# A change to a kernel

A Trainium2 kernel in raw Bass. Each change is traced through the code before it is run; then its result is given, and at the end why.

## The inputs

From the reference program:

~~~python
kernel_name = 'mk_early_fusion_d1_tok_img512_r4_ea23ac'
~~~

The reference program's inputs, by name, type and shape:

~~~text
x: float32 [32, 3, 224, 224]
txt: float32 [32, 77, 128]
L0_tok_w: float32 [128, 768]
L0_tok_b: float32 [128]
L0_attn_w_qkv: float32 [384, 128]
L0_attn_b_qkv: float32 [384]
L0_attn_w_pre: float32 [8, 8]
L0_attn_w_post: float32 [8, 8]
L0_attn_w_out: float32 [128, 128]
L0_attn_b_out: float32 [128]
L0_ffn_Wg: float32 [128, 8]
L0_ffn_W1: float32 [8, 128, 512]
L0_ffn_b1: float32 [8, 512]
L0_ffn_W2: float32 [8, 512, 128]
L0_ffn_b2: float32 [8, 128]
L0_ffn_ln_g: float32 [128]
L0_ffn_ln_b: float32 [128]
L0_ffn_out_g: float32 [128]
L0_ffn_out_b: float32 [128]
~~~

## The kernel

This version passes the check below. Parts that the changes do not touch are left out, as marked.

~~~python
import numpy as np
import concourse.bass as bass
from concourse import mybir
from contextlib import ExitStack
B, C, IMG, P16 = 32, 3, 224, 16
HP = IMG // P16
TXT, D, NH, DH = 77, 128, 8, 16
NE, FH = 8, 512
NPATCH = HP * HP
N = NPATCH + TXT
R = NPATCH // 2
NT = 3
NV = N + N % 2
NP = NT * R
FULL = N // 128
RT = N - FULL * 128
NR = 2
HR = NH // NR
RM = HR * RT
MQ = FULL * 128
NU = NH + 1
# ... lines 22 to 28 left out
TT = 256
# ... lines 30 to 34 left out
EB = 4
# ... lines 36 to 58 left out
def early_fusion_kernel(nc, x, txt, w_tok, w_qkvr, small_in, w1, b2, w2, rope, tail, tiota,
# ... lines 60 to 62 left out
    ALU, ACT, AX = mybir.AluOpType, mybir.ActivationFunctionType, mybir.AxisListType
    ctx = ExitStack()
    with ctx:
        def sb(name, shape, dt=f32):
            return ctx.enter_context(nc.sbuf_tensor(name, shape, dt))
# ... lines 68 to 70 left out
        part, at = {}, 0
        for name, (rows_, shape) in SMALL.items():
            size = int(np.prod(shape))
            part[name] = small[0:rows_, at:at + size]
# ... lines 75 to 77 left out
            at += size
        (bqk, bv, wpre, wpostc, wpost, wout, bout, btok, wgate, lng, lnb, outg, outb, idn, b1c, iot, cst, trf, own,
         fold) = (part[name] for name in SMALL)
        wtok = sb("wtok", [KP, QP, D])
# ... lines 82 to 88 stand in the diff
        w2s = sb("w2s", [128, NE * FC * D])
        b2hl = sb("b2hl", [128, NE * D], f32r)
        cosT = sb("cosT", [D, 2, NP])
# ... lines 92 to 94 left out
        one3 = sb("one3", [R, NT])
# ... lines 96 to 107 left out
        hold = sb("hold", [R, 4])
# ... lines 109 to 112 left out
        xnT = sb("xnT", [D, NP])
        xnR = sb("xnR", [D, HR, RT])
        rc = sb("rc", [D, 2, NP])
        rsn = sb("rsn", [D, 2, NP])
        qT = sb("qT", [D, 2, NP])
        kT = sb("kT", [D, NP])
        QR = 4
        at = 0
        khi, klo = (rounded_[:, i * 2 * NP:(i + 1) * 2 * NP].rearrange("p (u n) -> p u n", u=2) for i in range(2))
# ... lines 122 to 129 stand in the diff
        nmax = sb("nmax", [128, NU, 2])
        esum = sb("esum", [128, NU, 2])
        rsum = sb("rsum", [128, NU, 2])
        E = sb("E", [128, EB, 2, NW])
        ER = sb("ER", [RM, 2, NW])
        EK = sb("EK", [128, NR, 2, HR, RT])
        EO = sb("EO", [RM, 2, NR, HR, RT])
        AT = sb("AT", [128, NH, FULL, N])
        ATR = sb("ATR", [RM, NR, N])
        bvs = sb("bvs", [D, 2])
        oT = sb("oT", [D, NP])
        H1 = sb("H1", [R, NT, D])
        mv2 = sb("mv2", [R, NT, 2])
        nr2 = sb("nr2", [R, 2, NT])
        kept = sb("kept", [R, B, 2, NT])
# ... lines 145 to 147 left out
        y2 = sb("y2", [R, NT, D])
# ... lines 149 to 159 left out
        mk = sb("mk", [R, 2, NT, NE])
        cm = sb("cm", [R, 2, NT, NE])
        ms = sb("ms", [R, NT, NE])
        msb = sb("msb", [R, NT, NE], bf16)
        dd = sb("dd", [R, NT, NE])
        tokb = sb("tokb", [R, NT, NE])
# ... lines 166 to 172 stand in the diff
        ntl = sb("ntl", [1, NE])
        cum = sb("cum", [1, NE])
        adr = sb("adr", [1, 3, NE])
# ... lines 176 to 188 left out
        def parts(buf, count, size, at=0):
# ... lines 190 to 199 left out
        PS = ctx.enter_context(nc.psum_tensor("PS", [128, 8, 512], f32))
        TB, ACC, MA, MB = 4, 5, 6, 7
        acc = PS[:, ACC, 0:N]
# ... lines 203 to 211 stand in the diff
        block = ctx.enter_context(nc.Block())
        def below(b, n):
            return isinstance(b, int) and b < n
# ... lines 215 to 218 left out
        def behind(i, u, lag, has):
            if u < lag:
                return (i - 1, u - lag + NU) if has["res"] else None
# ... lines 222 to 238 left out
        def slots(eng, total, stages, by_expert=()):
# ... lines 240 to 273 left out
        def _(sp):
# ... lines 275 to 292 left out
            def step(i, par, has):
                if has["load"]:
                    load(i + 2, par)
                if has["res"]:
                    sp.wait_ge(S["h1"], i)
# ... lines 298 to 302 left out
            sp.wait_ge(S["ends_ready"], 1)
            _, ends = nc.values_load_multi_w_load_instructions(basu[0:1, :], engines=[sp.engine], min_val=0,
                                                               max_val=DUMMY - TT)
            for row in [*ends, DUMMY]:
                sp.dma_start(routed[bass.ds(row, TT), :].rearrange("(h p) c -> p h c", h=TH),
                             tailt[:].unsqueeze(1).broadcast_to([128, TH, ROW])).then_inc(S["tails"], 16)
            sp.wait_ge(S["table_ready"], 1)
            sp.wait_ge(S["tails"], 16 * (NE + 1))
            sp.wait_ge(S["scat0"], 48 * B)
            sp.wait_ge(S["scat1"], 48 * B)
            def load_tile(t, u):
                row = sp.value_load(tab[0:1, 1, bass.ds(t, 1)], min_val=0, max_val=DUMMY)
                if not below(t, UP):
                    sp.wait_ge(S["xT_ps"], t - UP + 1)
                    sp.wait_ge(S["cols"], t - UP + 1)
# ... lines 318 to 322 left out
            sp.wait_ge(S["kept_h"], 16 * B)
            def load_image(k, p):
                if not below(k, UP):
                    sp.wait_ge(S["fin"], k - UP + 1)
                rows = results[bass.ds(k * N, N), :]
                sp.dma_start(res[p][:, 0:2], rows[0:NPATCH, :].rearrange("(t p) w -> p t w", t=2)
                             ).then_inc(S[f"in{p}"], 16)
                sp.dma_start(res[p][0:TXT, 2], rows[NPATCH:N, :]).then_inc(S[f"in{p}"], 16)
                sp.dma_start(H3[p], h1_dram[k].rearrange("p (t d) -> p t d", t=NT)).then_inc(S[f"in{p}"], 16)
            def store(k, p):
                sp.wait_ge(S["fin"], k + 1)
                sp.dma_start(out[k, 0:NPATCH, :].rearrange("(t p) d -> p t d", t=2), fin[p][:, 0:2, :]
                             ).then_inc(S[f"st{p}"], 16)
                sp.dma_start(out[k, NPATCH:N, :], fin[p][0:TXT, 2, :]).then_inc(S[f"st{p}"], 16)
            slots(sp, B, [(2, load_image), (-2, store)])
            for u in range(UP):
                sp.wait_ge(S[f"st{u}"], 8 * B)
        @block.gpsimd
        def _(pool):
# ... lines 342 to 360 left out
            g_.tensor_scalar(wpre[:], wpre[:], DH ** -0.5, None, ALU.mult).then_inc(S["setup_gpsimd"], 1)
            def carry_wait(c):
                return g_.tensor_tensor(holdp[:, c:c + 1], epsT[:, 0:1], epsT[:, 0:1], ALU.add)
            def norm1(b):
                pool.wait_ge(S["stats1"], b + 1)
                g_.tensor_tensor(rs1[:], mv1[:, :, 1], epsT[:], ALU.add).then_inc(S["rstd1_steps"], 1)
                pool.wait_ge(S["rstd1_steps"], b + 1)
                g_.tensor_tensor(rs1[:], rs1[:], mhalf[:], ALU.pow).then_inc(S["rstd1"], 1)
            def hb(b, par):
# ... lines 370 to 372 left out
                if not below(b, 2):
                    pool.wait_ge(S["h1"], b - 1)
                g_.tensor_tensor(HB[:, par], H0[:], bout[:].unsqueeze(1).broadcast_to([R, NT, D]),
                                 ALU.add).then_inc(S["hb"], 1)
            def rope_add(b, par, n):
                pool.wait_ge(S["rope"], 4 * b + 2 * n + 2)
                if n == 0:
                    if not below(b, 2):
                        pool.wait_ge(S["q_lo"], NH * (b - 1))
                        pool.wait_ge(S["qr"], b - 1)
                    dst = qT[:, par]
                else:
# ... lines 385 to 397 stand in the diff
                pool.wait_ge(S["recip"], NU * i + u + 1)
                r, h = (u - 1) // HR, (u - 1) % HR
                if h == 0 and not below(i, 1):
                    pool.wait_ge(S["probsT_ps"], rest_no(i - 1, r) + 1)
                g_.tensor_tensor(EK[:, r, :, h], E[:, (u - 1) % EB, :, MQ:N],
                                 rsum[:, u].unsqueeze(2).broadcast_to([128, 2, RT]), ALU.mult).then_inc(S["rest"], 1)
            def norm2(b):
                st = S["rstd2_steps"]
                pool.wait_ge(S["stats2"], b + 1)
                if not below(b, 1):
                    pool.wait_ge(S["xhat"], b)
                g_.tensor_tensor(tv2[:, 0], mv2[:, :, 1], epsT[:], ALU.add).then_inc(st, 1)
                pool.wait_ge(st, 6 * b + 1)
                g_.tensor_tensor(nr2[:, 0], tv2[:, 0], mhalf[:], ALU.pow).then_inc(st, 1)
                pool.wait_ge(st, 6 * b + 2)
                g_.tensor_tensor(nm2[:], mv2[:, :, 0], nr2[:, 0], ALU.mult)
                g_.tensor_tensor(tv2[:, 1], mv2[:, :, 1], nr2[:, 0], ALU.mult).then_inc(st, 1)
                pool.wait_ge(st, 6 * b + 3)
                g_.tensor_tensor(nr2[:, 1], nm2[:], mone[:], ALU.mult).then_inc(S["rstd2"], 1)
                g_.tensor_tensor(tv2[:, 2], tv2[:, 1], nr2[:, 0], ALU.mult).then_inc(st, 1)
                pool.wait_ge(st, 6 * b + 4)
# ... lines 419 to 424 stand in the diff
                g_.tensor_tensor(ed1[:], ed[:], one3[:], ALU.add).then_inc(st, 1)
                pool.wait_ge(st, 5 * j + 1)
                g_.tensor_tensor(cf[:, 0, :], ed1[:], mone[:], ALU.pow).then_inc(st, 1)
                pool.wait_ge(st, 5 * j + 2)
                g_.tensor_tensor(cf[:, 1, :], ed[:], cf[:, 0, :], ALU.mult).then_inc(st, 1)
            def both_masks(j):
                st = S["share_steps"]
                pool.wait_ge(S["masks"], j + 1)
                g_.tensor_tensor(msb[:], mk[:, 0], mk[:, 1], ALU.add).then_inc(S["both"], 1)
                g_.tensor_tensor(ms[:], mk[:, 0], mk[:, 1], ALU.add).then_inc(st, 1)
                pool.wait_ge(st, 5 * j + 4)
                g_.tensor_tensor(cm[:].rearrange("p k t e -> p (k t) e"), mk[:].rearrange("p k t e -> p (k t) e"),
                                 cf[:].rearrange("p k t -> p (k t)").unsqueeze(2).broadcast_to([R, 2 * NT, NE]),
                                 ALU.mult)
                g_.tensor_tensor(dd[:], ms[:], tokb[:], ALU.mult).then_inc(st, 1)
            def routed_columns(j, par):
                pool.wait_ge(S["share_steps"], 5 * j + 5)
                pool.wait_ge(S["xhat"], j + 1)
# ... lines 443 to 448 stand in the diff
                    pool.wait_ge(S["xhat"], j + 1)
                    carry_wait(par)
                for t in range(NT):
                    rows = R if t < 2 else TXT
                    g_.indirect_dma_start(
                        out=routed, out_offset=bass.IndirectOffsetOnAxis(ap=slu[0:rows, par, k, t:t + 1], axis=0),
                        in_=xr[0:rows, par, t, :], in_offset=None).then_inc(S[f"scat{par}"], 16)
# ... lines 456 to 460 left out
            hb(0, 0)
            def step(i, par, has):
                for u in range(NU):
# ... lines 464 to 469 stand in the diff
                        scatter(i - 3, 1 - par, 1)
                    if u == 3 and has["emb"]:
                        norm1(i + 1)
                    if u == 5 and has["res"]:
                        norm2(i - 1)
                    if u == 6:
                        if has["emb"]:
# ... lines 477 to 480 left out
                    if u == 7:
                        if has["emb"]:
                            rope_add(i + 1, 1 - par, 1)
                        if has["rout"]:
                            both_masks(i - 2)
                            routed_columns(i - 2, par)
# ... lines 487 to 492 stand in the diff
                if not below(t, UP):
                    pool.wait_ge(S["carried"], t - UP + 1)
                pool.wait_ge(S["out_sb"], t + 1)
                pool.wait_ge(S["place"], t + 1)
                carry_wait(2 + u).then_inc(S["carried"], 1)
                for h in range(TH):
                    g_.indirect_dma_start(
                        out=results.rearrange("n (k d) -> (n k) d", k=2),
                        out_offset=bass.IndirectOffsetOnAxis(ap=du[:, u, h, :], axis=0), in_=OT[:, u, h, :],
                        in_offset=None, bounds_check=2 * B * N - 1, oob_is_err=False).then_inc(S[f"out{u}"], 16)
            slots(pool, TILES, [(0, scatter_out)])
# ... lines 504 to 507 left out
            def norm3(k, p):
                pool.wait_ge(S["stats3"], k + 1)
                st = S["rstd3_steps"]
                g_.tensor_tensor(nm3[:, p], mv3[:, p, :, 0], mone[:], ALU.mult)
                g_.tensor_tensor(rs3[:, p], mv3[:, p, :, 1], epsT[:], ALU.add).then_inc(st, 1)
                pool.wait_ge(st, 2 * k + 1)
                g_.tensor_tensor(rs3[:, p], rs3[:, p], mhalf[:], ALU.pow).then_inc(st, 1)
                pool.wait_ge(st, 2 * k + 2)
                g_.tensor_tensor(nm3[:, p], nm3[:, p], rs3[:, p], ALU.mult).then_inc(S["rstd3"], 1)
            slots(pool, B, [(0, norm3), (0, residual3)])
        @block.scalar
        def _(act):
# ... lines 520 to 526 left out
            def q_hi(i, par, g):
                act.wait_ge(S["qk_sb"], 2 * i + 1)
                if below(i, 1) and g == 0:
                    act.wait_ge(S["setup_gpsimd"], 5)
                if g >= QR:
                    act.wait_ge(S["scores_ps"], NU * i + g - QR + 2)
                elif not below(i, 1):
# ... lines 534 to 544 stand in the diff
                    if below(i, 1):
                        act.wait_ge(S["setup_gpsimd"], 4)
                    else:
                        act.wait_ge(S["probsT_ps"], turn_no(i - 1, 0) + 1)
                        act.wait_ge(S["own"], i)
                elif u > EB or not below(i, 1):
                    old = (i, u - EB) if u > EB else (i - 1, u - EB + NH)
                    act.wait_ge(S["probsT_ps"], turn_no(*old) + 1)
                    act.wait_ge(S["rest"], NH * old[0] + old[1])
                for t in range(2):
                    rows, bank = (RM, ER[:, t, 0:N]) if u == 0 else (128, E[:, (u - 1) % EB, t, 0:N])
                    nc.scalar.activation(bank, PS[0:rows, 2 * ((par + u) % 2) + t, 0:N], ACT.Exp,
                                         bias=nmax[0:rows, u, t:t + 1], accum_out=esum[0:rows, u, t:t + 1]
                                         ).then_inc(S["exp"], 1)
            def scaled(i, u):
                act.wait_ge(S["recip"], NU * i + u + 1)
# ... lines 561 to 567 left out
                last.then_inc(S["probs_act"], 1)
            def probsT(i, u):
                act.wait_ge(S["probsT_ps"], turn_no(i, u) + 1)
                if u == 0:
                    if not below(i, 1):
                        act.wait_ge(S["av_ps"], NH * i)
                    nc.scalar.copy(AT[:, :, :, MQ:N].rearrange("p g c q -> p c g q"),
                                   PS[:, TB, 0:FULL * NH * RT].rearrange("p (c g q) -> p c g q", c=FULL, g=NH)
                                   ).then_inc(S["probsT_sb"], 1)
                else:
                    if not below(i, 1):
                        act.wait_ge(S["av_ps"], NH * (i - 1) + u)
                    nc.scalar.copy(AT[:, u - 1, :, 0:MQ], PS[:, TB, :].rearrange("p (c q) -> p c q", c=FULL)
                                   ).then_inc(S["probsT_sb"], 1)
            def restT(i, r):
                act.wait_ge(S["probsT_ps"], rest_no(i, r) + 1)
                if not below(i, 1):
                    act.wait_ge(S["av_rest"], NR * (i - 1) + r + 1)
                nc.scalar.copy(ATR[:, r, :], PS[0:RM, TB, 0:N]).then_inc(S["probsT_sb"], 1)
            def attn_out(i):
# ... lines 588 to 590 left out
                else:
                    act.wait_ge(S["proj_ps"], i)
                nc.scalar.copy(oT[:, 0:N], acc).then_inc(S["attn_sb"], 1)
            def normedT(b):
# ... lines 595 to 598 left out
                nc.scalar.copy(xnT[:], PS[:, MA, 0:NP]).then_inc(S["xnT_sb"], 1)
            def x2_T(j):
                act.wait_ge(S["x2T_ps"], j + 1)
                if not below(j, 1):
                    act.wait_ge(S["gate_ps"], j)
                nc.scalar.activation(x2T[:], PS[:, MB, 0:NP], ACT.Identity, bias=lnb[:, 0:1], scale=lng[:, 0:1]
                                     ).then_inc(S["x2T_sb"], 1)
            def k_hi(b, par):
                act.wait_ge(S["qk_sb"], 2 * b + 2)
                if not below(b, 2):
                    act.wait_ge(S["scores_ps"], NU * (b - 1))
                nc.scalar.copy(khi[:, par], kT[:]).then_inc(S["k_hi"], 1)
            def normed2(j):
                act.wait_ge(S["rstd2"], j + 1)
                if not below(j, 1):
                    act.wait_ge(S["xhat"], j)
                for t in range(NT):
                    last = nc.scalar.activation(y2[:, t, :], H1[:, t, :], ACT.Identity, bias=nr2[:, 1, t:t + 1],
                                                scale=nr2[:, 0, t:t + 1])
                last.then_inc(S["y2"], 1)
            def xhat(j, par):
                act.wait_ge(S["y2"], j + 1)
                act.wait_ge(S["rstd2_steps"], 6 * j + 6)
                if not below(j, 2):
                    act.wait_ge(S[f"scat{par}"], 48 * (j - par))
                for t in range(NT):
                    last = nc.scalar.activation(xr[:, par, t, 0:D], y2[:, t, :], ACT.Copy, scale=rr2[:, t:t + 1])
# ... lines 626 to 632 stand in the diff
                for u in range(NU):
                    if u == 8 and has["emb"]:
                        k_hi(i + 1, 1 - par)
# ... lines 636 to 642 left out
                    if lead and lead[1] > 0:
                        q_hi(lead[0], par if u + 3 < NU else 1 - par, lead[1] - 1)
                    if has["attn"]:
                        exps(i, par, u)
                    if head and head[1] in (HR, NH):
                        restT(head[0], head[1] // HR - 1)
                    if u == 0 and has["rout"]:
                        xhat(i - 2, par)
# ... lines 651 to 653 left out
                        attn_out(i - 1)
                    if u == 5 and has["rout"]:
                        act.wait_ge(S["logit_gap"], i - 1)
# ... lines 657 to 664 stand in the diff
            act.wait_ge(S["b1_kept"], 1)
            def rounded(t, u):
                act.wait_ge(S["xT_ps"], t + 1)
                if not below(t, 2):
                    act.wait_ge(S["hidden_ps"], 2 * (t - 1))
                nc.scalar.copy(xhi[:, u % 2], PS[:, u % 2, 0:TT]).then_inc(S["x_hi"], 1)
            def gelu(t, u, e):
                if not below(t, 2):
                    act.wait_ge(S["out_ps"], t - 1)
                for c in range(FC):
                    if c % 2 == 0:
                        act.wait_ge(S["hidden_ps"], 2 * t + c // 2 + 1)
                    at = (c % 2) * TT
# ... lines 678 to 699 left out
        def _(dve):
# ... lines 701 to 709 left out
            v.tensor_tensor(bias2[1][:], bias[:], bias2[0][:].bitcast(f32), ALU.subtract).then_inc(S["bias_lo"], 1)
            dve.wait_ge(S["small_weights"], 16)
            v.tensor_copy(trb[:], trf[:])
            v.tensor_reduce(bvs[:, 0:1], wpostc[:], AX.X, ALU.add).then_inc(S["bv_sum"], 1)
            dve.wait_ge(S["bv_sum"], 1)
            v.tensor_tensor(bvs[:, 1:2], bvs[:, 0:1], bv[:], ALU.mult).then_inc(S["bv_cols"], 1)
# ... lines 716 to 725 left out
            def token_stats(b):
# ... lines 727 to 731 left out
                v.tensor_tensor(H0[:, 0:2, :], PS[0:R, MA, 0:2 * D].rearrange("p (t d) -> p t d", t=2),
                                btok[:].unsqueeze(1).broadcast_to([R, 2, D]), ALU.add).then_inc(S["h0"], 1)
# ... lines 734 to 744 left out
            def rope_mul(b, n):
                for m, (dst, bank) in enumerate(((rc, MA), (rsn, MB))):
                    dve.wait_ge(S["qk_ps"], 4 * b + 2 * n + m + 1)
                    if m == 0 and not below(b, 1):
                        dve.wait_ge(S["qk_sb"], 2 * b - 1 + n)
                    v.scalar_tensor_tensor(dst[:, n, :], PS[:, bank, 0:NP], bqk[:, 2 * n + m:2 * n + m + 1],
                                           cosT[:, m, :], ALU.add, ALU.mult).then_inc(S["rope"], 1)
            def values(b, par, half):
                dve.wait_ge(S["v_ps"], b + 1)
                h0, h1 = half * HR, (half + 1) * HR
                if not below(b, 2):
                    dve.wait_ge(S["av_ps"], NH * (b - 1))
                    dve.wait_ge(S["av_rest"], NR * (b - 1))
                v.tensor_tensor(VP[:, par, h0:h1],
                                PS[:, MA, 0:MQ].rearrange("p (c d) -> p c d", c=FULL).unsqueeze(1).broadcast_to(
                                    [128, HR, FULL, D]),
                                wpost[:, h0:h1, :].unsqueeze(2).broadcast_to([128, HR, FULL, D]), ALU.mult
                                ).then_inc(S["vp"], 1)
                if half == 1:
                    v.tensor_tensor(VR[:, par], PS[0:RM, MA, MQ:MQ + D].unsqueeze(1).broadcast_to([RM, NR, D]),
                                    wpost[0:RM, NH:NH + NR, :], ALU.mult).then_inc(S["vp_rest"], 1)
            def q_lo(i, par, g):
                dve.wait_ge(S["q_hi"], NH * i + g + 1)
# ... lines 768 to 777 stand in the diff
            def row_sums(i, u):
                dve.wait_ge(S["exp"], 2 * (NU * i + u + 1))
                rows = RM if u == 0 else 128
                v.reciprocal(rsum[0:rows, u], esum[0:rows, u]).then_inc(S["recip"], 1)
            def head_probs(i, u):
                dve.wait_ge(S["recip"], NU * i + u + 1)
                tile = E[:, (u - 1) % EB, 0, 0:MQ]
                v.tensor_scalar(tile, tile, rsum[:, u, 0:1], None, ALU.mult).then_inc(S["probs"], 1)
            def own_keys(i, par):
                dve.wait_ge(S["probs_act"], NU * i + 1)
                if not below(i, 2):
                    dve.wait_ge(S["probsT_ps"], rest_no(i - 2, NR - 1) + 1)
# ... lines 790 to 792 left out
                last.then_inc(S["own"], 1)
            def head_max(i, par, u):
                dve.wait_ge(S["scores_ps"], NU * i + u + 1)
                rows, b0 = RM if u == 0 else 128, 2 * ((par + u) % 2)
                v.tensor_reduce(nmax[0:rows, u], PS[0:rows, b0:b0 + 2, 0:N], AX.X, ALU.max, negate=True
                                ).then_inc(S["max"], 1)
            def residual(j, par):
                dve.wait_ge(S["proj_ps"], j + 1)
                dve.wait_ge(S["hb"], j + 1)
                if not below(j, 1):
                    dve.wait_ge(S["y2"], j)
                    dve.wait_ge(S["kept_h"], 16 * j)
                v.tensor_tensor(H1[:], PS[0:R, MB, 0:NT * D].rearrange("p (t d) -> p t d", t=NT), HB[:, par],
# ... lines 806 to 814 stand in the diff
                              ).then_inc(S["gate_sb"], 1)
            def top(j):
                dve.wait_ge(S["gate_sb"], j + 1)
                v.tensor_copy(hold[:, 1:2], gl[:, 0, 0:1])
                for t in range(NT):
                    last = v.max(m8[:, t, :], gl[:, t, :])
                last.then_inc(S["top8"], 1)
                dve.wait_ge(S["top8"], j + 1)
                v.tensor_tensor(dl[:], m8[:, :, 1], m8[:, :, 0], ALU.subtract).then_inc(S["logit_gap"], 1)
                for t in range(NT):
                    last = v.max_index(ix8[:, t, :], m8[:, t, :], gl[:, t, :])
                last.then_inc(S["choice_steps"], 1)
            def experts(j):
                cs = S["choice_steps"]
                dve.wait_ge(cs, 3 * j + 1)
                v.tensor_copy(ixf[:].rearrange("p k t -> p t k"), ix8[:, :, 0:2]).then_inc(cs, 1)
                dve.wait_ge(cs, 3 * j + 2)
                v.tensor_tensor(eq[:].rearrange("p k t e -> p (k t) e"),
                                iot[:].unsqueeze(1).broadcast_to([R, 2 * NT, NE]),
# ... lines 834 to 857 stand in the diff
            rope_mul(0, 1)
# ... lines 859 to 865 stand in the diff
                dve.wait_ge(S["w1_loaded"], 32)
                v.tensor_scalar(w1hi[:, a * 2048:(a + 1) * 2048], stage[:, a, :], lng[:, 0:1], None, ALU.mult
                                ).then_inc(S["w1_hi"], 1)
                dve.wait_ge(S["w1_hi"], a + 1)
                v.scalar_tensor_tensor(w1lo[:, a * 2048:(a + 1) * 2048], stage[:, a, :], lng[:, 0:1],
                                       w1hi[:, a * 2048:(a + 1) * 2048].bitcast(f32), ALU.mult, ALU.subtract
                                       ).then_inc(S["weights_rounded"], 1)
            q_lo(0, 0, 0)
            def step(i, par, has):
                for u in range(NU):
# ... lines 876 to 881 left out
                        head_max(i, par, u)
                    if has["emb"]:
                        if u in (6, 7):
# ... lines 885 to 897 stand in the diff
                        first_weights(u // 4)
                    if has["emb"]:
                        if u == 3:
                            token_stats(i + 1)
                        if u == 4:
                            normed(i + 1)
# ... lines 904 to 911 stand in the diff
                            top(i - 2)
# ... lines 913 to 919 stand in the diff
            ts = S["table_steps"]
            done = [0]
            def then(ins):
                done[0] += 1
                ins.then_inc(ts, 1)
                dve.wait_ge(ts, done[0])
            region = cst[0:1, 2, 0, :]
            dve.wait_ge(S["w2_loaded"], 48)
            v.tensor_copy(basu[:], base[0:1, :]).then_inc(S["ends_ready"], 1)
            then(v.tensor_tensor(cnt[:], base[0:1, :], region, ALU.subtract))
            then(v.tensor_scalar(cni[:, 0], cnt[:], TT - 1.0, None, ALU.add))
            then(v.tensor_scalar(cni[:, 1], cni[:, 0], 8, None, ALU.logical_shift_right))
            then(v.tensor_copy(ntl[:], cni[:, 1]))
            then(v.tensor_copy(cum[:, 0:1], ntl[:, 0:1]))
            for e in range(1, NE):
                then(v.tensor_tensor(cum[:, e:e + 1], cum[:, e - 1:e], ntl[:, e:e + 1], ALU.add))
            then(v.tensor_tensor(adr[:, 0], cum[:], ntl[:], ALU.subtract))
            then(v.tensor_scalar(adr[:, 1], adr[:, 0], -float(TT), None, ALU.mult))
            then(v.tensor_tensor(adr[:, 2], adr[:, 1], region, ALU.add))
            then(v.tensor_tensor(adr[:, 0, 0:NE - 1], adr[:, 2, 1:NE], adr[:, 2, 0:NE - 1], ALU.subtract))
# ... lines 940 to 952 left out
            v.tensor_copy(hold[0:1, 3:4], tabf[:, 0, 0:1]).then_inc(S["table_ready"], 1)
            def columns(t, u, e):
# ... lines 955 to 958 left out
                v.tensor_copy(cd[:, u].unsqueeze(3),
                              XB[:, u, :, D:ROW].rearrange("p h (k e) -> p h k e", k=2)[:, :, :, bass.ds(e, 1)]
                              ).then_inc(S["cols"], 1)
                dve.wait_ge(S["cols"], t + 1)
                v.tensor_copy(du[:, u], cd[:, u, :, 1:2]).then_inc(S["place"], 1)
            def weights(t, u, e):
                if not below(t, 2):
                    dve.wait_ge(S["hidden_ps"], 2 * (t - 1))
                v.tensor_copy(W1[:, u % 2], w1hl[:, :, bass.ds(e * FH, FH)]).then_inc(S["w_sb"], 1)
            def split(t, u):
                dve.wait_ge(S["x_hi"], t + 1)
                v.tensor_tensor(xlo[:, u % 2], PS[:, u % 2, 0:TT], xhi[:, u % 2].bitcast(f32), ALU.subtract
                                ).then_inc(S["x_lo"], 1)
            def result(t, u):
                dve.wait_ge(S["out_ps"], t + 1)
                v.tensor_tensor(OT[:, u], PS[:, 6 + u % 2, 0:TH * D].rearrange("p (h d) -> p h d", h=TH),
# ... lines 975 to 980 stand in the diff
                              ).then_inc(S["nr3"], 1)
            def sum3(k, p):
                dve.wait_ge(S[f"in{p}"], 12 * (k - p) + 48)
                v.tensor_tensor(T3[p], RES[p][:, :, 0, :], RES[p][:, :, 1, :], ALU.add).then_inc(S["t3"], 1)
            def sum3y(k, p):
                dve.wait_ge(S["y3"], k + 1)
                dve.wait_ge(S["t3"], 2 * k + 1)
                v.tensor_tensor(T3[p], T3[p], Y3[p], ALU.add).then_inc(S["t3"], 1)
# ... lines 989 to 995 left out
            def output(k, p):
                dve.wait_ge(S["residual3"], k + 1)
                if not below(k, UP):
                    dve.wait_ge(S[f"st{p}"], 8 * (k - p))
                dve.wait_ge(S["g3"], k + 1)
                v.tensor_tensor(fin[p], T3[p], H3[p], ALU.add).then_inc(S["fin"], 1)
            slots(dve, B, [(3, stats_back), (0, sum3), (-2, scale3), (0, sum3y), (-2, output), (0, stats3)])
        @block.tensor
        def _(pe):
            mm, tr = nc.tensor.matmul, nc.tensor.transpose
            def tok(b, p, t):
                if t == 0:
# ... lines 1008 to 1010 left out
                    else:
                        pe.wait_ge(S["vp"], 2 * b)
# ... lines 1013 to 1024 left out
            def qk(b, n, m):
# ... lines 1026 to 1031 left out
                elif not below(b, 2):
                    pe.wait_ge(S["h1"], b - 1)
                w_ = (2 * n + m) * D
                mm(PS[:, (MA, MB)[m], 0:NP], wqkv[:, w_:w_ + D], xnT[:], start=True, stop=True
                   ).then_inc(S["qk_ps"], 1)
            def vproj(b):
                pe.wait_ge(S["rope"], 4 * b + 3)
                keys = [xnT[:, t * 128:(t + 1) * 128] for t in range(FULL)] + [xnR[:].rearrange("p a n -> p (a n)")]
                for t, rows in enumerate([128] * FULL + [RM]):
                    last = mm(PS[0:rows, MA, t * D:(t + 1) * D], keys[t], wqkv[:, 4 * D:5 * D], start=True, stop=True)
# ... lines 1042 to 1061 stand in the diff
                if not (below(i, 1) and u == 0):
                    pe.wait_ge(S["probsT_sb"], n)
                pe.wait_ge(S["probs_act"], NU * i + u + 1)
                if u > 0:
                    pe.wait_ge(S["probs"], NH * i + u)
                for t in range(2):
                    for c in range(FULL):
                        keys = slice(c * 128, (c + 1) * 128)
                        if u == 0:
                            at = (c * 2 + t) * RM
                            last = tr(PS[:, TB, at:at + RM], ER[:, t, keys], idn[0:RM, 0:RM])
                        else:
                            at = (c * 2 + t) * 128
                            last = tr(PS[:, TB, at:at + 128], E[:, (u - 1) % EB, t, keys], idn[:])
                last.then_inc(S["probsT_ps"], 1)
            def rest_T(i, par, r):
                pe.wait_ge(S["probsT_sb"], rest_no(i, r))
                pe.wait_ge(S["own"], i + 1)
                pe.wait_ge(S["rest"], NH * i + (r + 1) * HR)
                for t in range(2):
                    tr(PS[0:RM, TB, t * 128:(t + 1) * 128], EK[:, r, t].rearrange("p g n -> p (g n)"), idn[:])
                mm(PS[0:RM, TB, MQ:N], EO[:, par, r].rearrange("p g n -> p (g n)"), fold[:], start=True, stop=True
                   ).then_inc(S["probsT_ps"], 1)
            def weighted(i, par, g):
                pe.wait_ge(S["probsT_sb"], turn_no(i, g + 1) + 1)
                if g == 0:
                    pe.wait_ge(S["vp"], 2 * (i + 1))
                    if not below(i, 1):
                        pe.wait_ge(S["attn_sb"], i)
                for c in range(FULL):
                    last = mm(acc, VP[:, par, g, c, :], AT[:, g, c, :], start=(g == 0 and c == 0), stop=False)
                last.then_inc(S["av_ps"], 1)
            def weighted_rest(i, par, r):
                pe.wait_ge(S["probsT_sb"], rest_no(i, r) + 1)
                pe.wait_ge(S["vp_rest"], i + 1)
                mm(acc, VR[:, par, r, :], ATR[:, r, :], start=False, stop=(r == NR - 1)).then_inc(S["av_rest"], 1)
            def proj(j):
                pe.wait_ge(S["attn_sb"], j + 1)
                if not below(j, 1):
                    pe.wait_ge(S["gate_sb"], j)
                for t in range(NT):
                    last = mm(PS[0:R, MB, t * D:(t + 1) * D], oT[:, t * R:(t + 1) * R], wout[:], start=True, stop=True)
                last.then_inc(S["proj_ps"], 1)
            def x2T_(j, par):
                pe.wait_ge(S["xhat"], j + 1)
                if not below(j, 1):
                    pe.wait_ge(S["pos_read"], j)
# ... lines 1109 to 1112 left out
                last.then_inc(S["x2T_ps"], 1)
            def gate(j):
                pe.wait_ge(S["x2T_sb"], j + 1)
# ... lines 1116 to 1118 left out
                last.then_inc(S["gate_ps"], 1)
            def rank(j, emb):
                pe.wait_ge(S["both"], j + 1)
                if emb:
                    pe.wait_ge(S["rope"], 4 * (j + 4))
                elif below(j, B - 1):
                    pe.wait_ge(S["h1"], j + 2)
# ... lines 1126 to 1133 left out
                last.then_inc(S["rank_ps"], 1)
# ... lines 1135 to 1147 left out
            def shifted_bias():
                pe.wait_ge(S["exp"], 2 * NU * B)
# ... lines 1150 to 1154 left out
            def step(i, par, has):
                emb = has["emb"]
                for u in range(NU):
# ... lines 1158 to 1164 left out
                        weighted(last[0], lpar, last[1] - 1)
                        weighted_rest(last[0], lpar, last[1] // HR - 1)
                    if has["attn"]:
# ... lines 1168 to 1173 stand in the diff
                        weighted_rest(last[0], lpar, last[1] // HR - 1)
                    if head and head[1] in (HR, NH):
                        rest_T(head[0], hpar, head[1] // HR - 1)
# ... lines 1177 to 1180 left out
                    if emb:
# ... lines 1182 to 1186 left out
                            qk(i + 1, u - 6, 0)
                            qk(i + 1, u - 6, 1)
                    if u == 4 and has["res"]:
# ... lines 1190 to 1197 stand in the diff
            pe.wait_ge(S["bias_loaded"], 16)
            pe.wait_ge(S["w2_loaded"], 48)
            pe.wait_ge(S["weights_rounded"], 2)
# ... lines 1201 to 1207 left out
            def hidden(t, u):
# ... lines 1209 to 1211 left out
                for c in range(FC):
                    if c % 2 == 0 and not below(t, 2):
                        pe.wait_ge(S["gelu"], 2 * (t - 2) + c // 2 + 1)
                    cols, at = slice(c * 128, (c + 1) * 128), (c % 2) * TT
# ... lines 1216 to 1233 left out
def kernel(x, txt, L0_tok_w, L0_tok_b, L0_attn_w_qkv, L0_attn_b_qkv, L0_attn_w_pre, L0_attn_w_post, L0_attn_w_out,
# ... lines 1235 to 1249 left out
    pos = np.arange(NP)
# ... lines 1251 to 1267 left out
    def rows(vec, count=R):
# ... lines 1269 to 1308 left out
~~~

## The check

Each version is built for the chip and then run in the instruction-level simulator with its race detector on. The run must end, and the outputs must be finite and agree with the reference within bounds. A version can fail by a data race, a semaphore race, a deadlock, NaN or inf, wrong values, a read of memory that it has not written, or a refusal by the build. The simulator fills memory that was never written with NaN and refuses most reads of bytes that still belong to an earlier tile. The race detector takes semaphore waits and drains, with what follows from them, as order. Queue order serves between TensorE's matmuls and transposes, except in the row-tile case below; on another engine it does not order a compute instruction's write after an earlier compute instruction's read, whatever the distance. It also counts as data races, when nothing orders them, two engines on one PSUM bank and 32-partition quadrant, reads included; two matmuls from different row tiles of one tiling mode into one bank and quadrant; and two Pool instructions in which different Q7 cores both read or both write the same 16 partitions, the cores being counted from each operand's start partition. A wait on an engine's compute instruction covers its earlier compute instructions. Most reads of SBUF or PSUM bytes last written under another tensor's name are refused, padding included.

## Change 1, to the kernel above

~~~diff
--- before.py
+++ after.py
@@ -82,7 +82,7 @@
         wqkv = sb("wqkv", [D, 5 * D])
         w1hl = sb("w1hl", [D, 2, NE * FH], f32r)
         w1hi, w1lo = w1hl[:, 0], w1hl[:, 1]
-        rounded_ = sb("rounded", [D, 4 * NP + 8 * MQ + 2 * NH * RT], f32r)
+        rounded_ = sb("rounded", [D, 4 * NP + 8 * MQ], f32r)
         W1 = rounded_[:, 0:4 * FH].rearrange("p (u a n) -> p u a n", u=2, a=2)
         xhi, xlo = (rounded_[:, 4 * FH + 2 * i * TT:4 * FH + 2 * (i + 1) * TT].rearrange("p (u n) -> p u n", u=2)
                     for i in range(2))
@@ -122,8 +122,6 @@
         at = 4 * NP
         qhi, qlo = (rounded_[:, at + i * QR * MQ:at + (i + 1) * QR * MQ].rearrange("p (u n) -> p u n", u=QR)
                     for i in range(2))
-        at += 2 * QR * MQ
-        qrh, qrl = (rounded_[:, at + i * NH * RT:at + (i + 1) * NH * RT] for i in range(2))
         qrf = sb("qrf", [D, NH, RT])
         VP = sb("VP", [128, 2, NH, FULL, D])
         VR = sb("VR", [RM, 2, NR, D])
@@ -166,7 +164,6 @@
         base = sb("base", [R, NE])
         ps_ = sb("pos", [R, NT, NE])
         sl = sb("sl", [R, 2, NT, NE])
-        slf = sb("slf", [R, 2, NT])
         slu = sb("slu", [R, 2, 2, NT], u32)
         cnt = sb("cnt", [1, NE])
         cni = sb("cni", [1, 2, NE], i32)
@@ -203,9 +200,9 @@
         names = """tok_weights qkv_weights small_weights w1_loaded w2_loaded setup_gpsimd setup_vector vp_rest w1_hi bv_sum bv_cols bv_ps bout_sb
             weights_rounded b1_ps b1_kept b2_zero bias_in bias_hi bias_lo bias_kept bias_loaded x0 x1 txt_loaded kept_h rest av_rest
             tok_ps xnT_ps qk_ps v_ps h0 bn1 bn2 bn3 stats1 stats2 stats3 rstd1 rstd1_steps xn xnT_sb hb rope qk_sb
-            k_hi k_lo q_hi q_lo qr qr_hi qr_lo vp scores_ps max exp recip probs probs_act own probsT_ps probsT_sb av_ps attn_sb proj_ps h1
-            rstd2 rstd2_steps y2 xhat x2T_ps x2T_sb gate_ps gate_sb top8 logit_gap gap_exp choice_steps masks both
-            share_steps routed_cols rank_ps pos_steps pos_read slots scat0 scat1 table_steps table_ready ends_ready
+            k_hi k_lo q_hi q_lo qr vp scores_ps max exp recip probs probs_act own probsT_ps probsT_sb av_ps attn_sb proj_ps h1
+            rstd2 kept_norm rstd2_steps y2 xhat x2T_ps x2T_sb gate_ps gate_sb top8 logit_gap gap_exp choice_steps masks both
+            share_steps routed_cols rank_ps pos pos_steps pos_read slots scat0 scat1 table_steps table_ready ends_ready
             tails row0 row1 row2 row3 xT_ps w_sb x_hi x_lo hidden_ps gelu out_ps out_sb cols place out0
             out1 out2 out3 in0 in1 in2 in3 nr3 y3 t3 rstd3 rstd3_steps carried residual3 c3 g3 fin st0 st1 st2 st3"""
         S = {n: sem(n) for n in names.split()}
@@ -385,13 +382,13 @@
                     if not below(b, 1):
                         pool.wait_ge(S["k_hi"], b)
                         pool.wait_ge(S["k_lo"], b)
+                        pool.wait_ge(S["scores_ps"], NU * (b - 1) + 1)
                     dst = kT[:]
                 g_.tensor_tensor(dst, rc[:, n, :], rsn[:, n, :], ALU.add).then_inc(S["qk_sb"], 1)
             def rest_queries(b, par):
                 pool.wait_ge(S["qk_sb"], 2 * b + 1)
                 if not below(b, 1):
-                    pool.wait_ge(S["qr_hi"], b)
-                    pool.wait_ge(S["qr_lo"], b)
+                    pool.wait_ge(S["scores_ps"], NU * (b - 1) + 1)
                 g_.tensor_tensor(qrf[:], qT[:, par, MQ:N].unsqueeze(1).broadcast_to([D, NH, RT]),
                                  wpre[:].unsqueeze(2).broadcast_to([D, NH, RT]), ALU.mult).then_inc(S["qr"], 1)
             def rest_keys(i, u):
@@ -419,6 +416,9 @@
                 g_.tensor_tensor(tv2[:, 0], tv2[:, 2], epsT[:], ALU.add).then_inc(st, 1)
                 pool.wait_ge(st, 6 * b + 5)
                 g_.tensor_tensor(rr2[:], tv2[:, 0], mhalf[:], ALU.pow).then_inc(st, 1)
+                pool.wait_ge(S["rstd2"], b + 1)
+                g_.tensor_tensor(kept[:, bass.ds(b, 1)].rearrange("p a n t -> p (a n) t"), nr2[:],
+                                 one3[:].unsqueeze(1).broadcast_to([R, 2, NT]), ALU.mult).then_inc(S["kept_norm"], 1)
             def shares(j):
                 st = S["share_steps"]
                 pool.wait_ge(S["gap_exp"], j + 1)
@@ -443,6 +443,20 @@
                 g_.tensor_tensor(xr[:, par, :, D:D + NE], cm[:, 0], cm[:, 1], ALU.add)
                 g_.tensor_tensor(xr[:, par, :, D + NE:ROW], dd[:], mk[:, 1], ALU.add)
                 g_.tensor_scalar(tokb[:], tokb[:], 2.0 * N, None, ALU.add).then_inc(S["routed_cols"], 1)
+            def place(j, par):
+                st = S["pos_steps"]
+                pool.wait_ge(S["pos"], j + 1)
+                g_.tensor_tensor(sl[:], mk[:], ps_[:].unsqueeze(1).broadcast_to([R, 2, NT, NE]), ALU.mult
+                                 ).then_inc(st, 1)
+                pool.wait_ge(st, 4 * j + 1)
+                for n, half in enumerate((4, 2, 1)):
+                    g_.tensor_tensor(sl[:, :, :, 0:half], sl[:, :, :, 0:half], sl[:, :, :, half:2 * half], ALU.add
+                                     ).then_inc(st, 1)
+                    pool.wait_ge(st, 4 * j + 2 + n)
+                if not below(j, 2):
+                    pool.wait_ge(S[f"scat{par}"], 48 * (j - par))
+                carry_wait(par)
+                g_.tensor_copy(slu[:, par], sl[:, :, :, 0]).then_inc(S["slots"], 1)
             def scatter(j, par, k):
                 if k == 0:
                     pool.wait_ge(S["slots"], j + 1)
@@ -464,6 +478,8 @@
                     before = behind(i, u, 1, has)
                     if before and before[1] > 0:
                         rest_keys(*before)
+                    if u == 0 and has["late"]:
+                        place(i - 3, 1 - par)
                     if u == (0 if has["res"] else 7) and has["late"]:
                         scatter(i - 3, 1 - par, 0)
                     if u == (1 if has["res"] else 7) and has["late"]:
@@ -487,6 +503,7 @@
                     if u == 8 and has["emb"]:
                         hb(i + 1, 1 - par)
             steps(pool, step)
+            place(B - 1, 1)
             scatter(B - 1, 1, 0)
             scatter(B - 1, 1, 1)
             def scatter_out(t, u):
@@ -534,11 +551,6 @@
                     act.wait_ge(S["scores_ps"], NU * (i - 1) + g + NH - QR + 2)
                 nc.scalar.activation(qhi[:, g % QR, :], qT[:, par, 0:MQ], ACT.Copy, scale=wpre[:, g:g + 1]
                                      ).then_inc(S["q_hi"], 1)
-            def qr_hi(b):
-                act.wait_ge(S["qr"], b + 1)
-                if not below(b, 1):
-                    act.wait_ge(S["scores_ps"], NU * (b - 1) + 1)
-                nc.scalar.copy(qrh[:], qrf[:].rearrange("p g n -> p (g n)")).then_inc(S["qr_hi"], 1)
             def exps(i, par, u):
                 act.wait_ge(S["max"], NU * i + u + 1)
                 if u == 0:
@@ -626,7 +638,6 @@
                 last.then_inc(S["xhat"], 1)
             normedT(0)
             k_hi(0, 0)
-            qr_hi(0)
             q_hi(0, 0, 0)
             q_hi(0, 0, 1)
             def step(i, par, has):
@@ -657,8 +668,6 @@
                         nc.scalar.activation(ed[:], dl[:], ACT.Exp).then_inc(S["gap_exp"], 1)
                     if u == 5 and has["emb"]:
                         normedT(i + 1)
-                    if u == 7 and has["emb"]:
-                        qr_hi(i + 1)
                     if u == 7 and has["res"]:
                         normed2(i - 1)
             steps(act, step)
@@ -768,10 +777,6 @@
                 dve.wait_ge(S["qk_sb"], 2 * i + 1)
                 v.scalar_tensor_tensor(qlo[:, g % QR, :], qT[:, par, 0:MQ], wpre[:, g:g + 1],
                                        qhi[:, g % QR, :].bitcast(f32), ALU.mult, ALU.subtract).then_inc(S["q_lo"], 1)
-            def qr_lo(b):
-                dve.wait_ge(S["qr_hi"], b + 1)
-                v.tensor_tensor(qrl[:], qrf[:].rearrange("p g n -> p (g n)"), qrh[:].bitcast(f32), ALU.subtract
-                                ).then_inc(S["qr_lo"], 1)
             def k_lo(b, par):
                 dve.wait_ge(S["k_hi"], b + 1)
                 v.tensor_tensor(klo[:, par], kT[:], khi[:, par].bitcast(f32), ALU.subtract).then_inc(S["k_lo"], 1)
@@ -806,9 +811,6 @@
                                 ALU.add).then_inc(S["h1"], 1)
                 dve.wait_ge(S["h1"], j + 1)
                 stats(H1, mv2, j, S["bn2"], S["stats2"])
-            def keep(j):
-                dve.wait_ge(S["rstd2"], j + 1)
-                v.tensor_copy(kept[:, bass.ds(j, 1)].rearrange("p a n t -> p (a n) t"), nr2[:])
             def logits(j):
                 dve.wait_ge(S["gate_ps"], j + 1)
                 v.tensor_copy(gl[:], PS[0:R, MB, 0:NT * NE].rearrange("p (t e) -> p t e", t=NT)
@@ -834,24 +836,18 @@
                                 ixf[:].rearrange("p k t -> p (k t)").unsqueeze(2).broadcast_to([R, 2 * NT, NE]),
                                 ALU.is_equal).then_inc(cs, 1)
                 dve.wait_ge(cs, 3 * j + 3)
+                if not below(j, 1):
+                    dve.wait_ge(S["slots"], j)
                 v.tensor_tensor(mk[:], eq[:], cst[:, 0:2], ALU.mult).then_inc(S["masks"], 1)
-            def places(j, par):
-                st = S["pos_steps"]
+            def places(j):
                 dve.wait_ge(S["rank_ps"], j + 1)
-                dve.wait_ge(S["routed_cols"], j + 1)
+                if not below(j, 1):
+                    dve.wait_ge(S["slots"], j)
                 v.tensor_tensor(ps_[:], PS[0:R, MB, 0:NT * NE].rearrange("p (t e) -> p t e", t=NT),
-                                base[:].unsqueeze(1).broadcast_to([R, NT, NE]), ALU.add).then_inc(st, 1)
-                dve.wait_ge(st, 3 * j + 1)
-                for k in range(2):
-                    v.tensor_tensor(sl[:, k], mk[:, k], ps_[:], ALU.mult)
+                                base[:].unsqueeze(1).broadcast_to([R, NT, NE]), ALU.add).then_inc(S["pos"], 1)
+                dve.wait_ge(S["pos"], j + 1)
                 v.tensor_tensor(base[:], PS[0:R, MB, NT * NE:(NT + 1) * NE], base[:], ALU.add
                                 ).then_inc(S["pos_read"], 1)
-                dve.wait_ge(S["pos_read"], j + 1)
-                v.tensor_reduce(slf[:], sl[:], AX.X, ALU.add).then_inc(st, 1)
-                dve.wait_ge(st, 3 * j + 2)
-                v.tensor_copy(slu[:, par], slf[:]).then_inc(st, 1)
-                dve.wait_ge(st, 3 * j + 3)
-                v.tensor_copy(hold[:, 2:3], slf[:, 0, 0:1]).then_inc(S["slots"], 1)
             token_stats(0)
             normed(0)
             rope_mul(0, 0)
@@ -859,7 +855,6 @@
             for half in range(2):
                 values(0, 0, half)
             k_lo(0, 0)
-            qr_lo(0)
             dve.wait_ge(S["bv_ps"], 1)
             v.tensor_tensor(bout[:], PS[0:R, MB, 0:D], bout[:], ALU.add).then_inc(S["bout_sb"], 1)
             def first_weights(a):
@@ -885,13 +880,13 @@
                             rope_mul(i + 1, u - 6)
                         if u == 8:
                             k_lo(i + 1, 1 - par)
-                            qr_lo(i + 1)
                     lead = ahead_of(i, u, 2, has)
                     if lead and lead[1] > 0:
                         q_lo(lead[0], par if u + 2 < NU else 1 - par, lead[1] - 1)
+                    if u == 8 and has["emb"]:
+                        values(i + 1, 1 - par, 0)
                     if u == 0 and has["attn"] and has["res"]:
-                        for half in range(2):
-                            values(i, par, half)
+                        values(i, par, 1)
                     if u == 2 and has["attn"]:
                         own_keys(i, par)
                     if u in (3, 5) and below(i, 1):
@@ -904,8 +899,6 @@
                     if u == 5 and has["res"]:
                         residual(i - 1, 1 - par)
                     if has["rout"]:
-                        if u == 1:
-                            keep(i - 2)
                         if u == 3:
                             logits(i - 2)
                         if u == 4:
@@ -913,7 +906,7 @@
                         if u == 6:
                             experts(i - 2)
                         if u == 8:
-                            places(i - 2, par)
+                            places(i - 2)
             steps(dve, step)
             dve.wait_ge(S["b1_ps"], 1)
             v.tensor_tensor(b1f[:], PS[:, 0, 0:NE * FC], b1c[:], ALU.add).then_inc(S["b1_kept"], 1)
@@ -975,6 +968,8 @@
                                 cd[:, u, :, 0:1].broadcast_to([128, TH, D]), ALU.mult).then_inc(S["out_sb"], 1)
             slots(dve, TILES, [(2, split), (2, weights), (1, columns), (0, result)], (weights, columns))
             def stats_back(k, p):
+                if below(k, 1):
+                    dve.wait_ge(S["kept_norm"], B)
                 if not below(k, UP):
                     dve.wait_ge(S["y3"], k - UP + 1)
                 v.tensor_copy(nr3[:, p], kept[:, bass.ds(k, 1)].rearrange("p a n t -> p (a n) t")
@@ -1042,20 +1037,25 @@
                 last.then_inc(S["v_ps"], 1)
             def scores(i, par, u):
                 if u == 0:
-                    pe.wait_ge(S["qr_lo"], i + 1)
-                    pe.wait_ge(S["k_lo"], i + 1)
+                    pe.wait_ge(S["qr"], i + 1)
+                    pe.wait_ge(S["qk_sb"], 2 * i + 2)
                 else:
                     pe.wait_ge(S["q_lo"], NH * i + u)
+                    if u == 1:
+                        pe.wait_ge(S["k_lo"], i + 1)
                 if not (below(i, 1) and u < 2):
                     pe.wait_ge(S["exp"], 2 * (NU * i + u - 1))
+                bank = 2 * ((par + u) % 2)
                 for t in range(2):
-                    rows, cols = (RM, slice(t * RM, (t + 1) * RM)) if u == 0 else (128, slice(t * 128, (t + 1) * 128))
-                    hi, lo = (qrh[:, cols], qrl[:, cols]) if u == 0 else (qhi[:, (u - 1) % QR, cols],
-                                                                          qlo[:, (u - 1) % QR, cols])
-                    o = PS[0:rows, 2 * ((par + u) % 2) + t, 0:NV]
-                    mm(o, hi, khi[:, par, 0:NV], start=True, stop=False)
-                    mm(o, hi, klo[:, par, 0:NV], start=False, stop=False)
-                    last = mm(o, lo, khi[:, par, 0:NV], start=False, stop=True)
+                    if u == 0:
+                        last = mm(PS[0:RM, bank + t, 0:N], qrf[:].rearrange("p g n -> p (g n)")[:, t * RM:(t + 1) * RM],
+                                  kT[:, 0:N], start=True, stop=True)
+                    else:
+                        hi, lo = (q[:, (u - 1) % QR, t * 128:(t + 1) * 128] for q in (qhi, qlo))
+                        o = PS[:, bank + t, 0:NV]
+                        mm(o, hi, khi[:, par, 0:NV], start=True, stop=False)
+                        mm(o, hi, klo[:, par, 0:NV], start=False, stop=False)
+                        last = mm(o, lo, khi[:, par, 0:NV], start=False, stop=True)
                 last.then_inc(S["scores_ps"], 1)
             def probs_T(i, u):
                 n = turn_no(i, u)
@@ -1168,6 +1168,8 @@
                         scores(i, par, u)
                     if head:
                         probs_T(*head)
+                    if u == 8 and emb:
+                        vproj(i + 1)
                     if u != 3 and last and last[1] > 0:
                         weighted(last[0], lpar, last[1] - 1)
                     if u != 3 and last and last[1] == HR:
@@ -1190,8 +1192,6 @@
                         proj(i - 1)
                     if u == 8 and has["rout"]:
                         rank(i - 2, emb)
-                    if u == 8 and emb:
-                        vproj(i + 1)
             steps(pe, step)
             pe.wait_ge(S["table_ready"], 1)
             pe.wait_ge(S["attn_sb"], B)
~~~

### Trace

1. The diff, hunk by hunk.
- `rounded` loses 272 columns; `qrh`, `qrl` and `slf` go.
- Semaphores: `qr_hi`, `qr_lo` go; `kept_norm`, `pos` come.
- `rope_add` n=1 and `rest_queries` wait on `scores_ps`.
- `norm2` (Pool) writes `kept`; DVE `keep` goes.
- New Pool `place` takes `sl`, `slu`, `slots` from DVE `places`; it is called at u=0 and after the loop.
- ACT `qr_hi` and DVE `qr_lo` go.
- `experts` and `places` wait on `slots`; `places` keeps `ps_` and `base`.
- `values` half 0 and `vproj` move to u=8.
- `stats_back` waits on `kept_norm`.
- `scores` at u=0 multiplies fp32 `qrf` by `kT`.

2. Sizes. NP=294, MQ=256, so `rounded` holds 1176+2048=3224 columns. `W1` takes 2048 and `xhi`/`xlo` end at 2048+1024=3072. They fit, and space shrinks.

3. Is the u=0 score legal and ordered? `qrf[...][:, t*RM:(t+1)*RM]` is [128,68] and `kT[:, 0:N]` is [128,273], both fp32, into one bank per t with `start=True, stop=True`. `head_max` and `exps` read 0:N, which is what is written. It waits for `qr` i+1 and `qk_sb` 2i+2; two `rope_add` increments per image make 2(i+1), so `kT` is complete. At u=1, `k_lo` i+1 brings `khi` and `klo`, before `khi` is used. Rewriting `kT` for b waits for `scores_ps` 9(b-1)+1, the u=0 score of b-1, together with `k_hi` and `k_lo`. `rest_queries` has the same wait for `qrf`. Both score waits come from step b-1's first trip, while these Pool calls come late in that step, so no circle forms.

4. Does `kept` on Pool race with the next `nr2`? Its read is followed, one image later, by `nr2[:, 0]` written after `pool.wait_ge(st, 6 * b + 1)`, a wait on a later Pool instruction, which covers the earlier read. `nr2[:, 1]` is complete through `pool.wait_ge(S["rstd2"], b + 1)`. The six `rstd2_steps` increments are unchanged. The operands are [98,2,3], in SBUF, starting at partition 0. The setup of `one3` is left out. `stats_back` waits for `kept_norm` 32 at k=0, and `norm2` runs 32 times.

5. Removed with `keep`: a DVE wait on `rstd2`. Could `mv2` now be overwritten early? `residual(j)` waits for `y2` j, whose `normed2` waited for `rstd2`, issued after `rstd2_steps` 6b+3. The `mv2` reads are covered.

6. `place`, counts. Per image: the product (1), adds of width 4, 2, 1 (2, 3, 4). For j=0 the waits are 1, 2, 3, 4; for j=1 5, 6, 7, 8; for j=31 125 to 128. Each matches. The adds put the sum of eight in `sl[..., 0]`, writing in place element for element. `slu[:, par]` waits for 48(j-par): two earlier-parity images make 96 per pair, agreeing with six DMAs of 16. The step i call has j=i-3, parity 1-par; the final one is `place(B - 1, 1)`, 31 being odd.

7. Is `mk` or `ps_` overwritten while Pool reads? `experts(j)` and `places(j)` both wait for `slots` j, meaning `place(j-1)` finished. `place(j-1)` sits at Pool step j+2, u=0; `experts(j)` is at step j+2, u=6. `place` needs `pos` j from step j+1, u=8. No deadlock. The next `sl` write waits for `pos`, and DVE issued that after waiting for `slots`, so the `slu` copy's read is closed too. The scatter waits for `slots`, whose Pool increment follows the `xr` writes.

8. Removed with the old `places`: the wait on `routed_cols`. Is `dl` still safe in `top(j+1)`? `places(j)` waits for `rank_ps` j+1; `rank` waits for `both`, on Pool after `shares`, which waited for `gap_exp` j+1. That chain closes it.

9. `vproj` and `values` at u=8. `vproj` waits for `rope` 4b+3, so MA's readers at u=6 and u=7 are past it. Half 0 waits for `v_ps` and for `av_ps` 8(b-1), that is, image b-2's use of the same VP half. PE reaches `vproj` after `probs_T`, whose DVE inputs come from lines before `head_max`. Half 1 at u=0 precedes `weighted`, which asks for `vp` 2(i+1). `tok` asks for both halves before touching MA.

10. Also removed: `dve.wait_ge(S["pos_read"], j + 1)`. It ordered DVE's own `base` write. Who orders that write before the next `base` read? In the loop, `x2T_(j+1)` waits for `pos_read` j+1 and PE's later `rank_ps` j+2 is waited for by `places(j+1)`. The loop is covered.

11. After the loop the chain must be found again. The last trip, `places(31)`, issues `v.tensor_tensor(base[:], ...).then_inc(S["pos_read"], 1)`, bringing `pos_read` to 32. DVE then runs `dve.wait_ge(S["b1_ps"], 1)`, the `b1f` add, `dve.wait_ge(S["w2_loaded"], 48)` and `v.tensor_copy(basu[:], base[0:1, :])`. Neither printed wait names `pos_read`; `x2T_` reaches only 31.

12. Could `b1_ps` imply it? `shifted_bias` waits for `exp`. Its call is unseen, but after `steps(pe, step)` PE waits at once for `table_ready`, which DVE gives only after `b1_ps`. The call therefore sits inside the steps, ahead of `rank(31)`, the last line of the final trip. `places(31)` needs that rank, so `b1_ps` cannot follow `base`'s last write. `w2_loaded` is a weight load; nothing printed ties it to `pos_read`.

13. Does DVE queue order serve? The Trainium skill (VectorE: DVE Perf Modes) says the DRAIN between Vector operations does not make a same-engine read after write safe without a semaphore, though one intervening operation removed the staleness it measured. Here `b1f` intervenes, so values are likely right, but the check takes only waits and drains as order. The old wait after the `base` write supplied that order; now `basu`, and then `cnt`, read `base` with none.

14. Weighing. Counts, shapes and the other moved reads close. What stands is the read of `base` into `basu` after the final `places`, unordered on every schedule by the printed lines. Doubt remains over the unseen `w2_loaded` issue and over how strictly the detector treats a read after a write at distance two on one engine. The forecast is a data race on `base`.

Verdict before the run: it fails with a data race (chance of passing: 33 in 100).

### Result

The version failed with a data race.

~~~text
RaceCondition: Single-core race (core 0)
READ(base) without proper synchronization with prior op WRITE(base) which is DVE instruction #2478, but this READ is only synchronized with DVE instructions through #2477.
Prior Instruction I-5899 : DVE TensorTensor wait:S[pos]>=32 out=[dt.float32@base_set:[[8, 98], [1, 8]]] in=[dt.float32@PS_set+3608:[[4096, 98], [1, 8]], dt.float32@base_set:[[8, 98], [1, 8]]] op=AluOpType.add  update:S[pos_read]++1
Current Instruction I-5903 : DVE TensorCopy wait:S[w2_loaded]>=48 out=[dt.uint32@basu_set:[[8, 1], [1, 8]]] in=[dt.float32@base_set:[[8, 1], [1, 8]]]  update:S[ends_ready]++1
  Fil
~~~

## Trying a fix

Steps 11 and 13 found this. I-5899 is the `base` add in `places(31)`, DVE #2478, raising `pos_read`; I-5903 is the `basu` copy, waiting only on `w2_loaded`, with DVE order reaching #2477. The copy needs `pos_read` 32; `cnt` then follows too.

~~~diff
--- before.py
+++ after.py
@@ -919,4 +919,5 @@
             region = cst[0:1, 2, 0, :]
             dve.wait_ge(S["w2_loaded"], 48)
+            dve.wait_ge(S["pos_read"], B)
             v.tensor_copy(basu[:], base[0:1, :]).then_inc(S["ends_ready"], 1)
             then(v.tensor_tensor(cnt[:], base[0:1, :], region, ALU.subtract))
~~~

Each of the 32 `places` calls raises `pos_read` once, so `wait_ge` B is met exactly when the last `base` add completes, and both `basu` and `cnt` come behind it. The write is earlier on the same queue, so the wait cannot deadlock, and no space changes. Within the loop, `x2T_` and `rank` already carry the order. The remaining risk is a second fault in the later, partly unseen phases, such as `kept` or the tail after `table_ready`. Chance of passing: 88 in 100.

The patched version passed the check.

The run confirms that the `pos_read` wait closes the reported race and that no second fault follows it in the simulator; the patched version was not run on a chip. The patch cures the fault: `basu`, and `cnt` after it, now read a finished `base`. It keeps the whole change and gives up only the copy's freedom to start before the last `base` add completes. The wait could equally stand before the `b1f` add.

## Why change 1 failed

The check states the deciding rule: waits and drains, with what follows from them, are order, and DVE queue order alone does not cover this read after a write. Before the change, `dve.wait_ge(S["pos_read"], j + 1)` directly after the `base` add, there for the `slf` chain, also protected the read after the loop. Chip harm is unclear and not run: right values are likely, not guaranteed.

The trace in hindsight. The forecast was right, by the real cause. Steps 10, 11 and 13 decided it: the removed `pos_read` wait, followed past the loop to `basu`.

Step 6 is false in "two earlier-parity images make 96 per pair": one image alone makes 96, two values of `k` times three `t` times 16. The wait `48 * (j - par)` at j=2, par=0 is 96, image 0 only; the closing stands. Step 1 is false in listing `vproj` among the moves to u=8: its call was already under `if u == 8 and emb:` and only moved up within that trip, from after `rank` to after `probs_T`; only half 0 of `values` came to u=8.

Step 12 rested on the unseen call of `shifted_bias`, step 8 on the unseen call of `shares`, and step 9 partly on unseen PE and DVE lines.

The failing run settles both doubts in step 14: `w2_loaded` brings no order, and an intervening `b1f` add does not satisfy the detector.

To carry over. When a block of work moves from one engine to another, list the waits removed with it and follow each buffer they ordered to its next reader, including readers after the loop's last trip.
